# A change to a kernel

A Trainium2 kernel in raw Bass. Each change is traced through the code before it is run; then its result is given, and at the end why.

## The inputs

From the reference program:

~~~python
kernel_name = 'mk_sandwich_d1_jaxref_r2_46a774'
_drawn_inputs = setup_inputs
def setup_inputs(seed: int=0):
    np.random.seed(seed)
    _w = jnp.asarray
    def _L0_attn_setup():
        import jax, jax.numpy as jnp
        import numpy as np
        from jax import lax
        B, T, D, H = (4, 2048, 512, 16)
        d = D // H
        key = jax.random.key(seed)
        k0, k1, k2, k3, k4 = jax.random.split(key, 5)
        s = 1.0 / np.sqrt(D)
        x = jax.random.normal(k0, (B, T, D), dtype=jnp.float32)
        Wv = jax.random.normal(k1, (D, D), dtype=jnp.float32) * s
        Wo = jax.random.normal(k2, (D, D), dtype=jnp.float32) * s
        Wg = jax.random.normal(k3, (H, D), dtype=jnp.float32) * s
        Wb = jax.random.normal(k4, (H, D), dtype=jnp.float32) * s
        return {'x': x, 'Wv': Wv, 'Wo': Wo, 'Wg': Wg, 'Wb': Wb}
    _L0_attn_in = _L0_attn_setup()
    def _L0_ffn_setup():
        import jax, jax.numpy as jnp
        import numpy as np
        LN_EPS = 0.001
        EPS = 1e-05
        QB = 128.0
        def ste_round(x):
            return x + jax.lax.stop_gradient(jnp.round(x) - x)
        key = jax.random.key(seed)
        k1, k2 = jax.random.split(key)
        x = jax.random.normal(k1, (4, 4096, 512), dtype=jnp.float32)
        weight = jax.random.normal(k2, (512, 512), dtype=jnp.float32) * 0.02
        ln_gamma = jnp.ones((512,), dtype=jnp.float32)
        ln_beta = jnp.zeros((512,), dtype=jnp.float32)
        return {'x': x, 'weight': weight, 'ln_gamma': ln_gamma, 'ln_beta': ln_beta}
    _L0_ffn_in = _L0_ffn_setup()
    _d = {'L0_attn_x': _L0_attn_in['x'], 'L0_attn_Wv': _L0_attn_in['Wv'], 'L0_attn_Wo': _L0_attn_in['Wo'], 'L0_attn_Wg': _L0_attn_in['Wg'], 'L0_attn_Wb': _L0_attn_in['Wb'], 'L0_ffn_weight': _L0_ffn_in['weight'], 'L0_ffn_ln_gamma': _L0_ffn_in['ln_gamma'], 'L0_ffn_ln_beta': _L0_ffn_in['ln_beta']}
    _x0 = _d['L0_attn_x']
    _d['L0_attn_x'] = jax.random.normal(jax.random.fold_in(jax.random.key(seed), 1), (4, 4096, 512), dtype=_x0.dtype)
    del _x0
    return _d
def setup_inputs(seed=0):
    import zlib
    import numpy as np
    out = dict(_drawn_inputs(seed))
    spreads = {'L0_ffn_ln_gamma': (1.0, 0.2), 'L0_ffn_ln_beta': (0.0, 0.1)}
    factors = {}
    for name, (base, spread) in spreads.items():
        noise = np.random.default_rng([zlib.crc32(name.encode()), seed]).standard_normal(out[name].shape)
        drawn = base * np.exp(spread * noise) if base else spread * noise
        out[name] = jnp.asarray(drawn.astype(out[name].dtype))
    for name, factor in factors.items():
        out[name] = (out[name] * factor).astype(out[name].dtype)
    return out
~~~

## The kernel

This version passes the check below. Parts that the changes do not touch are left out, as marked.

~~~python
from contextlib import ExitStack
import concourse.bass as bass
from concourse import mybir
ALU = mybir.AluOpType
ACT = mybir.ActivationFunctionType
AX_X = mybir.AxisListType.X
F32 = mybir.dt.float32
F16 = mybir.dt.float16
I32 = mybir.dt.int32
RMAX = bass.bass_isa.ReduceOp.max
RADD = bass.bass_isa.ReduceOp.add
P = 128
B, T, D, H = 4, 4096, 512, 16
HD = D // H
C = P // B
KB = D // P
NT = T // C
BODY = 8
HALF = C // 2
LN_EPS = 1e-5
FFN_LN_EPS = 1e-3
QB, Q_EPS = 128.0, 1e-5
NORM2_MIN = 1e-24
LN_SHIFT = 40
G = 4
NG = NT // G
PARTS3 = ((0, 0), (0, 1), (1, 0))
def setup(nc, io, k):
    with ExitStack() as ctx:
        def sb(name, shape, dt=F32):
            return ctx.enter_context(nc.sbuf_tensor(name, shape, dt))
        def sem(name):
            return ctx.enter_context(nc.semaphore(name))
# ... lines 34 to 48 left out
        banks = [ctx.enter_context(nc.psum_tensor(f"sbank{i}", [P, D], F32)) for i in range(2)]
# ... lines 50 to 58 left out
        def _(sp):
            for n, src in (("v", io["Wv"]), ("o", io["Wo"]), ("f", io["Wf"])):
                sp.dma_start(raw[n][:, :, :], src.rearrange("(k p) n -> p k n", p=P)).then_inc(loaded[n], 16)
            sp.dma_start(raw_g[0:H, :], io["Wb"]).then_inc(loaded["g"], 16)
            sp.dma_start(raw_g[H:2 * H, :], io["Wg"]).then_inc(loaded["g"], 16)
            sp.dma_start(gb_rows[0:KB, :], io["gamma"].rearrange("(k p) -> k p", p=P)).then_inc(loaded["rows"], 16)
            sp.dma_start(gb_rows[KB:2 * KB, :], io["beta"].rearrange("(k p) -> k p", p=P)).then_inc(loaded["rows"], 16)
            for dst, src in ((k["gamma_bc"], io["gamma"]), (k["beta_bc"], io["beta"])):
                sp.dma_start(dst[:, :], src.rearrange("(a n) -> a n", a=1).to_broadcast([P, D])).then_inc(loaded["bc"], 16)
            sp.wait_ge(loaded["bc"], 32)
# ... lines 69 to 173 left out
LAG_LOAD = 12
LAG_STATS = 11
LAG_VAR = 10
LAG_XHAT = 9
LAG_TURN = 9
LAG_NORM = 8
LAG_V = 7
LAG_GRAM = 6
LAG_OUT = -1
LAG_Y = -2
LAG_RES = -3
LAG_STATS2 = -4
LAG_Z = -5
LAG_XN = -6
LAG_MAX = -7
FIRST, LAST = -LAG_LOAD, NT - 1 - LAG_MAX
def attention(nc, io, k):
    with ExitStack() as ctx:
        def sb(name, shape, dt=F32):
            return ctx.enter_context(nc.sbuf_tensor(name, shape, dt))
        def bank(name):
            return ctx.enter_context(nc.psum_tensor(name, [P, D], F32))
        def sem(name):
            return ctx.enter_context(nc.semaphore(name))
        x_in = sb("x_in", [P, 4, D])
        x_res = sb("x_res", [P, 4, D])
# ... lines 200 to 214 left out
        g_exp = sb("g_exp", [P, 2, 2 * H])
        g_den = sb("g_den", [P, 2 * H])
        gates = sb("gates", [P, 8, 2 * H])
        gate = sb("gate", [P, 8, H])
        key = sb("key", [P, 2, D])
        key_t = sb("key_t", [P, 8, H, C])
        key_b = sb("key_b", [P, 8, D])
        b_mask = sb("b_mask", [P, 2, H, C])
        m_t = sb("m_t", [P, 2, H, C])
        sys = sb("sys", [P, 2, C, C])
        prod = sb("prod", [P, 2, HALF * HALF])
        t_t = sb("t_t", [P, 2, 2, H, C])
        rhs = sb("rhs", [P, 2, D])
        err = sb("err", [P, 2, D])
        state = sb("state", [P, 2, D])
        pred = sb("pred", [P, D])
        o_g = sb("o_g", [P, 2, D])
        ot = sb("ot", [P, 2, 2, KB, P], F16)
        y_sum = sb("y_sum", [P, 2])
        y_mean = sb("y_mean", [P, 4, 2])
        y_var = sb("y_var", [P, 2])
        y_sc = sb("y_sc", [P, 2, 4])
        y_n = sb("y_n", [P, 2, D])
        x1 = sb("x1", [P, 4, D])
        z_sum = sb("z_sum", [P, 2])
        z_mean = sb("z_mean", [P, 4, 2])
        z_var = sb("z_var", [P, 2])
        z_sc = sb("z_sc", [P, 2, 5])
        z = sb("z", [P, 2, D])
        xn_g = sb("xn_g", [P, D])
        xn = sb("xn", [P, 2, D])
        ps_xt, ps_ot, ps_v, ps_g = bank("ps_xt"), bank("ps_ot"), bank("ps_v"), bank("ps_g")
        ps_gram, ps_chain, ps_s, ps_y = bank("ps_gram"), bank("ps_chain"), bank("ps_s"), bank("ps_y")
        x_loaded = [sem(f"x_loaded{i}") for i in range(4)]
        res_loaded = [sem(f"res_loaded{i}") for i in range(4)]
        x1_stored = [sem(f"x1_stored{i}") for i in range(4)]
        gate_done = [sem(f"gate_done{i}") for i in range(8)]
        elim_prod = [sem(f"elim_prod{i}") for i in range(2)]
        elim_done = [sem(f"elim_done{i}") for i in range(2)]
        names = """first_gate ln_sums ln_mean ln_var ln_veps ln_rstd ln_scale xhat_done sq_done xt_psum xt_hi xt_lo
            ss_sum ss_done ln_done rn0_done rn_sq rn_half rn_done v_psum g_psum v_done gexp_done gden_done gates_done gate_moved
            key_done keyt_done keyb_done bmask_done gram_psum mt_done
            sys_done diag_done tt_done
            pred_psum rhs_done err_psum err_done s_psum state_done
            pred_done o_done ot_psum ot_hi ot_lo y_psum
            y_sums y_mean y_var y_veps y_rstd y_scale yn_done x1_done
            z_sums z_mean z_var z_gain z_veps z_rstd z_scale z_done z_kept xng_done xn_done max_done""".split()
        s = {n: sem(n) for n in names}
        def spread(a):
            return a.unsqueeze(2).to_broadcast([P, H, HD])
        def heads(a):
            return a.rearrange("p (h e) -> p h e", h=H)
        def on(base, step, lag):
            n = times(base, BODY, step + lag)
            return n, (step + lag) % BODY, not isinstance(n, int) or 0 <= n < NT
        def upto(count):
            return min(count, NT) if isinstance(count, int) else count
        def times(base, many, more):
            return more if base is None else base * many + more
        def wait(eng, semaphore, count):
            if not isinstance(count, int) or count > 0:
                eng.wait_ge(semaphore, count)
        def quads(base, step, lag):
            return times(base, BODY // 4, (step + lag) // 4)
        def eights(base, step, lag):
            return times(base, BODY // 8, (step + lag) // 8)
        def run(eng, step):
            turns = (NT - LAG_LOAD) // BODY
            for j in range(FIRST, BODY):
                step(None, j)
            with eng.Fori(1, turns) as base:
                for i in range(BODY):
                    step(base, i)
            for j in range(turns * BODY, LAST + 1):
                step(None, j)
        def later(l, part):
            def at(ring):
                return xt[:, ring % 4, part, :, :].rearrange("p k (b t) -> p k b t", b=B)
            return (at(l + 3)[:, :, :, C - 1:C], at(l)[:, :, :, 0:C - 1],
                    ps_xt[:, :].rearrange("p (k b t) -> p k b t", k=KB, b=B))
        block = ctx.enter_context(nc.Block())
        def rows(t, base, step, lag):
            return t[:, bass.ds(times(base, BODY * C, (step + lag) * C), C), :]
        def tile(t, ring):
            return t[:, ring, :]
        @block.sync
        def _(sp):
            def step(base, j):
                n, l, live = on(base, j, LAG_LOAD)
                if live:
                    wait(sp, s["xhat_done"], n - 3)
                    wait(sp, s["sq_done"], n - 3)
                    wait(sp, s["ln_sums"], n - 3)
                    sp.dma_start(tile(x_in, l % 4), rows(io["x"], base, j, LAG_LOAD)).then_inc(x_loaded[l % 4], 16)
                n, l, live = on(base, j, LAG_GRAM)
                if live:
                    wait(sp, s["gates_done"], n + 1)
                    sp.dma_start(gate[1:P, l, :], gates[0:P - 1, l, H:2 * H]).then_inc(s["gate_moved"], 16)
                    wait(sp, s["gate_moved"], n * 16 + 16)
                    if isinstance(n, int) and n == 0:
                        sp.wait_ge(s["first_gate"], 1)
                    sp.dma_start(gate[0:P:C, l, :], gates[C - 1:P:C, (l - 1) % 8, H:2 * H]).then_inc(gate_done[l], 16)
                n, l, live = on(base, j, 0)
                if live:
                    wait(sp, s["x1_done"], n - 3)
                    sp.dma_start(tile(x_res, l % 4), rows(io["x"], base, j, 0)).then_inc(res_loaded[l % 4], 16)
                n, l, live = on(base, j, LAG_STATS2)
                if live:
                    wait(sp, s["x1_done"], n + 1)
                    sp.dma_start(k["x1_dram"][bass.ds(n, 1), :, :].rearrange("a p d -> (a p) d"),
                                 x1[:, l % 4, :]).then_inc(x1_stored[l % 4], 16)
# ... lines 326 to 329 left out
        def _(pool):
            pool.memset(state[:, 0, :], 0.0).then_inc(s["state_done"], 1)
            pool.memset(gates[:, BODY - 1, :], 0.0).then_inc(s["first_gate"], 1)
            def step(base, j):
# ... lines 334 to 362 left out
                if live:
                    wait(pool, s["gates_done"], n + 1)
                    wait(pool, s["mt_done"], n - 1)
                    wait(pool, s["s_psum"], n - 7)
                    beta = gates[:, l, 0:H]
                    pool.tensor_tensor(b_mask[:, l % 2, :, :], spread(beta),
                                       k["neg_mask"][:, :].unsqueeze(1).to_broadcast([P, H, C]), ALU.mult).then_inc(s["bmask_done"], 1)
                    pool.tensor_tensor(heads(key_b[:, l, :]), heads(key[:, l % 2, :]), spread(beta),
                                       ALU.mult).then_inc(s["keyb_done"], 1)
                n, l, live = on(base, j, LAG_RES)
                if live:
                    wait(pool, s["y_var"], n + 1)
                    wait(pool, s["yn_done"], n - 1)
                    sc = y_sc[:, l % 2, :]
                    pool.tensor_tensor(sc[:, 2:3], y_var[:, l % 2:l % 2 + 1], k["attn_eps"][:, :], ALU.add).then_inc(s["y_veps"], 1)
                    wait(pool, s["y_veps"], n + 1)
                    pool.tensor_tensor(sc[:, 0:1], sc[:, 2:3], k["neg_half"][:, :], ALU.pow).then_inc(s["y_rstd"], 1)
                    wait(pool, s["y_rstd"], n + 1)
                    pool.tensor_tensor(sc[:, 1:2], y_mean[:, l % 4, 0:1], sc[:, 0:1], ALU.mult).then_inc(s["y_scale"], 1)
                n, l, live = on(base, j, LAG_V)
                if live:
                    wait(pool, s["rn_done"], n + 1)
                    wait(pool, s["keyt_done"], n - 1)
                    wait(pool, s["keyb_done"], n - 1)
                    pool.tensor_tensor(heads(key[:, l % 2, :]), heads(x_hat[:, l % 4, :]), spread(rn[:, l % 2, :]),
                                       ALU.mult).then_inc(s["key_done"], 1)
                n, l, live = on(base, j, LAG_Z)
                if live:
                    wait(pool, s["z_var"], n + 1)
                    wait(pool, s["z_done"], n - 1)
                    sc = z_sc[:, l % 2, :]
                    pool.tensor_tensor(sc[:, 2:3], z_var[:, l % 2:l % 2 + 1], k["z_gain"][:, :], ALU.mult).then_inc(s["z_gain"], 1)
                    wait(pool, s["z_gain"], n + 1)
                    pool.tensor_tensor(sc[:, 3:4], sc[:, 2:3], k["z_eps"][:, :], ALU.add).then_inc(s["z_veps"], 1)
                    wait(pool, s["z_veps"], n + 1)
                    pool.tensor_tensor(sc[:, 0:1], sc[:, 3:4], k["neg_half"][:, :], ALU.pow).then_inc(s["z_rstd"], 1)
                    wait(pool, s["z_rstd"], n + 1)
                    pool.tensor_tensor(sc[:, 1:2], z_mean[:, l % 4, 0:1], sc[:, 0:1], ALU.mult).then_inc(s["z_scale"], 1)
                    wait(pool, s["z_scale"], n + 1)
                    pool.tensor_copy(k["z_scale"][:, bass.ds(n * 2, 2)], sc[:, 0:2]).then_inc(s["z_kept"], 1)
                n, l, live = on(base, j, LAG_XN)
                if live:
                    wait(pool, s["z_done"], n + 1)
                    wait(pool, s["xn_done"], n)
                    pool.tensor_tensor(xn_g[:, :], z[:, l % 2, :], k["gamma_bc"][:, :], ALU.mult).then_inc(s["xng_done"], 1)
                    wait(pool, s["xng_done"], n + 1)
                    wait(pool, s["max_done"], n - 1)
                    pool.tensor_tensor(xn[:, l % 2, :], xn_g[:, :], k["beta_bc"][:, :], ALU.add).then_inc(s["xn_done"], 1)
                n, l, live = on(base, j, LAG_RES)
                if live:
                    wait(pool, s["yn_done"], n + 1)
                    pool.wait_ge(res_loaded[l % 4], quads(base, j, LAG_RES) * 16 + 16)
                    if not isinstance(n, int) or n >= 4:
                        pool.wait_ge(x1_stored[l % 4], quads(base, j, LAG_RES) * 16)
                    wait(pool, s["z_done"], n - 3)
                    pool.tensor_tensor(x1[:, l % 4, :], y_n[:, l % 2, :], x_res[:, l % 4, :], ALU.add).then_inc(s["x1_done"], 1)
                n, l, live = on(base, j, 0)
                if live:
                    wait(pool, s["err_done"], n + 1)
                    wait(pool, s["o_done"], n)
                    pool.tensor_tensor(pred[:, :], val[:, l, :], err[:, l % 2, :], ALU.subtract).then_inc(s["pred_done"], 1)
                    wait(pool, s["pred_done"], n + 1)
# ... lines 425 to 430 left out
        def _(act):
            def step(base, j):
                n, l, live = on(base, j, LAG_RES)
                if live:
                    wait(act, s["y_psum"], n + 1)
                    wait(act, s["y_sums"], n)
                    wait(act, s["y_mean"], n - 1)
                    nc.scalar.activation(unread["y", "sum"][:, :], ps_y[:, :], ACT.Copy,
                                         accum_out=y_sum[:, l % 2:l % 2 + 1]).then_inc(s["y_sums"], 1)
                n, l, live = on(base, j, LAG_STATS2)
                if live:
# ... lines 442 to 475 left out
                if live:
                    wait(act, s["ln_scale"], n + 1)
                    act.wait_ge(x_loaded[l % 4], quads(base, j, LAG_XHAT) * 16 + 16)
                    wait(act, s["xt_psum"], n - 3)
                    wait(act, s["key_done"], n - 3)
                    sc = ln_sc[:, l % 2, :]
                    nc.scalar.activation(x_hat[:, l % 4, :], x_in[:, l % 4, :], ACT.Identity,
                                         scale=sc[:, 0:1], bias=sc[:, 1:2]).then_inc(s["xhat_done"], 1)
                    wait(act, s["ss_sum"], n - 1)
                    nc.scalar.activation(x_sq[:, l % 2, :], x_in[:, l % 4, :], ACT.Square,
                                         scale=sc[:, 0:1], bias=sc[:, 1:2]).then_inc(s["sq_done"], 1)
                n, l, live = on(base, j, LAG_NORM)
                if live:
                    wait(act, s["ss_done"], n + 1)
                    wait(act, s["rn0_done"], n)
                    nc.scalar.activation(ss_ln[:, :], ss[:, l % 2, :], ACT.Ln, scale=float(2 ** LN_SHIFT)).then_inc(s["ln_done"], 1)
                    wait(act, s["ln_done"], n + 1)
                    wait(act, s["rn_done"], n - 1)
                    nc.scalar.activation(rn0[:, l % 2, :], ss_ln[:, :], ACT.Exp, scale=-0.5,
                                         bias=k["rn_bias"][:, 0:1]).then_inc(s["rn0_done"], 1)
                n, l, live = on(base, j, LAG_RES)
                if live:
                    wait(act, s["y_scale"], n + 1)
                    wait(act, s["x1_done"], n - 1)
                    sc = y_sc[:, l % 2, :]
                    nc.scalar.activation(y_n[:, l % 2, :], ps_y[:, :], ACT.Identity,
                                         scale=sc[:, 0:1], bias=sc[:, 1:2]).then_inc(s["yn_done"], 1)
                n, l, live = on(base, j, LAG_Z)
                if live:
                    wait(act, s["z_scale"], n + 1)
                    wait(act, s["xng_done"], n - 1)
                    wait(act, s["x1_done"], n + 1)
                    sc = z_sc[:, l % 2, :]
                    nc.scalar.activation(z[:, l % 2, :], x1[:, l % 4, :], ACT.Identity,
                                         scale=sc[:, 0:1], bias=sc[:, 1:2]).then_inc(s["z_done"], 1)
                n, l, live = on(base, j, LAG_V)
                if live:
                    wait(act, s["v_psum"], n + 1)
                    wait(act, s["o_done"], n - 7)
                    wait(act, s["rhs_done"], n - 7)
                    nc.scalar.activation(val[:, l, :], ps_v[:, :], ACT.Copy).then_inc(s["v_done"], 1)
                n, l, live = on(base, j, 0)
                if live:
# ... lines 519 to 549 left out
        def _(dve):
            def pair(base, j, ahead):
                q = j // 2 + ahead
                return times(base, BODY // 2, q), base is not None or 0 <= q < NT // 2, q % 2, times(base, BODY // 4, q // 2)
            def systems(base, j):
                q, live, r, _ = pair(base, j, 2)
                if live and j % 2 == 0:
                    wait(dve, s["mt_done"], q * 2 + 2)
                    wait(dve, s["tt_done"], q - 1)
                    dve.transpose(sys[:, r, :, :], m_t[:, :, :, :].rearrange("p a h i -> p i (a h)")).then_inc(s["sys_done"], 1)
            def diagonal(base, j):
                q, live, r, _ = pair(base, j, 2)
                if live and j % 2 == 0:
                    dve.wait_ge(s["sys_done"], q + 1)
                    flat = sys[:, r, :, :].rearrange("p i k -> p (i k)")
                    dve.memset(flat[:, 0:C * C:C + 1], 1.0).then_inc(s["diag_done"], 1)
            def solve(base, j, part):
                lo, hi = (1, 8) if j % 2 == 0 else (8, HALF)
                mine = range(lo + (hi - lo) * part // 3, lo + (hi - lo) * (part + 1) // 3)
                for c in mine:
                    old, young = (pair(base, j, 1), c + HALF - 1), (pair(base, j, 2), c)
                    for (q, live, r, before), c in (old, young):
                        if not live:
                            continue
                        shape = [P, C - 1 - c, c]
                        tmp = prod[:, r, 0:(C - 1 - c) * c].rearrange("p (i k) -> p i k", k=c)
                        if c == 1:
                            dve.wait_ge(s["diag_done"], q + 1)
                        else:
                            dve.wait_ge(elim_done[r], before * (C - 2) + (c - 1))
                        dve.tensor_tensor(tmp, sys[:, r, c + 1:C, c:c + 1].to_broadcast(shape),
                                          sys[:, r, c:c + 1, 0:c].to_broadcast(shape), ALU.mult).then_inc(elim_prod[r], 1)
                    for (q, live, r, before), c in (old, young):
                        if not live:
                            continue
                        dst = sys[:, r, c + 1:C, 0:c]
                        tmp = prod[:, r, 0:(C - 1 - c) * c].rearrange("p (i k) -> p i k", k=c)
                        dve.wait_ge(elim_prod[r], before * (C - 2) + c)
                        dve.tensor_tensor(dst, dst, tmp, ALU.add).then_inc(elim_done[r], 1)
            def solved(base, j):
                q, live, r, before = pair(base, j, 1)
                if live and j % 2 == 1:
                    dve.wait_ge(elim_done[r], before * (C - 2) + (C - 2))
                    wait(dve, s["err_psum"], q * 2 - 2)
                    dve.transpose(t_t[:, r, :, :, :].rearrange("p a h i -> p i (a h)"), sys[:, r, :, :]).then_inc(s["tt_done"], 1)
            def step(base, j):
                n, l, live = on(base, j, LAG_GRAM)
                if live:
                    wait(dve, s["key_done"], n + 1)
                    wait(dve, s["pred_psum"], n - 7)
                    wait(dve, s["gram_psum"], n - 7)
                    dve.transpose(key_t[:, l, :, :], heads(key[:, l % 2, :])).then_inc(s["keyt_done"], 1)
                n, l, live = on(base, j, 0)
                if live:
                    wait(dve, s["pred_psum"], n + 1)
                    wait(dve, s["v_done"], n + 1)
                    wait(dve, s["err_psum"], n - 1)
                    dve.tensor_tensor(rhs[:, l % 2, :], val[:, l, :], ps_chain[:, :], ALU.subtract).then_inc(s["rhs_done"], 1)
# ... lines 608 to 617 left out
                if k_live:
                    wait(dve, s["sq_done"], m + 1)
                    wait(dve, s["ss_done"], m)
                    dve.tensor_reduce(ss_raw[:, :], heads(x_sq[:, k_l % 2, :]), AX_X, ALU.add).then_inc(s["ss_sum"], 1)
                if live:
                    wait(dve, s["rn_sq"], n + 1)
# ... lines 624 to 626 left out
                if k_live:
                    wait(dve, s["ss_sum"], m + 1)
                    wait(dve, s["ln_done"], m - 1)
                    wait(dve, s["rn_half"], m - 1)
                    dve.tensor_scalar(ss[:, k_l % 2, :], ss_raw[:, :], NORM2_MIN, None, ALU.max).then_inc(s["ss_done"], 1)
                if live:
                    wait(dve, s["rn_half"], n + 1)
                    wait(dve, s["key_done"], n - 1)
                    dve.scalar_tensor_tensor(out=rn[:, l % 2, :], in0=t[:, 1, :], scalar=1.5, in1=y,
                                             op0=ALU.add, op1=ALU.mult).then_inc(s["rn_done"], 1)
                solve(base, j, 1)
                o, o_l, o_live = on(base, j, LAG_OUT)
                if o_live:
                    wait(dve, s["ot_hi"], o + 1)
                    wait(dve, s["y_psum"], o - 1)
                    dve.tensor_tensor(ot[:, o_l % 2, 1, :, :].rearrange("p k t -> p (k t)"), ps_ot[:, :],
                                      ot[:, o_l % 2, 0, :, :].rearrange("p k t -> p (k t)"), ALU.subtract).then_inc(s["ot_lo"], 1)
                n, l, live = on(base, j, LAG_TURN)
                if live:
                    wait(dve, s["xt_hi"], n + 1)
                    wait(dve, s["g_psum"], n - 3)
                    (last_hi, most_hi, src), (last, most, _) = later(l, 0), later(l, 1)
                    dve.tensor_tensor(last, src[:, :, :, 0:1], last_hi, ALU.subtract)
                    dve.tensor_tensor(most, src[:, :, :, 1:C], most_hi, ALU.subtract).then_inc(s["xt_lo"], 1)
                n, l, live = on(base, j, LAG_V)
                if live:
                    wait(dve, s["gexp_done"], n + 1)
                    wait(dve, s["gates_done"], n)
                    dve.tensor_scalar(g_den[:, :], g_exp[:, l % 2, :], 1.0, None, ALU.add).then_inc(s["gden_done"], 1)
                m, m_l, m_live = on(base, j, LAG_GRAM)
                if m_live:
                    wait(dve, s["gram_psum"], m + 1)
                    wait(dve, s["bmask_done"], m + 1)
                    wait(dve, s["sys_done"], times(base, BODY // 2, (j + LAG_GRAM) // 2))
                    flat = m_t[:, m_l % 2, :, :].rearrange("p h i -> p (h i)")
                    dve.tensor_tensor(flat, ps_gram[:, :], b_mask[:, m_l % 2, :, :].rearrange("p h i -> p (h i)"),
                                      ALU.mult).then_inc(s["mt_done"], 1)
                if live:
                    wait(dve, s["gden_done"], n + 1)
                    wait(dve, gate_done[(l + 1) % 8], eights(base, j, LAG_V + 1) * 16)
                    wait(dve, s["keyb_done"], n - 7)
                    wait(dve, s["o_done"], n - 7)
                    dve.reciprocal(gates[:, l, :], g_den[:, :]).then_inc(s["gates_done"], 1)
                solve(base, j, 2)
                n, l, live = on(base, j, LAG_MAX)
                if live:
                    wait(dve, s["xn_done"], n + 1)
                    dve.tensor_reduce(k["row_max"][:, bass.ds(n, 1)], xn[:, l % 2, :], AX_X, ALU.max,
                                      apply_absolute_value=True).then_inc(s["max_done"], 1)
                solved(base, j)
            run(dve, step)
        @block.tensor
        def _(pe):
            def blocks():
                for h in range(H):
                    for b in range(B):
                        yield h, slice(C * b, C * b + C), slice(HD * h, HD * h + HD)
            def chain_ready(base, j):
                n, l, live = on(base, j, 0)
                if live:
                    wait(pe, s["state_done"], n + 1)
                    wait(pe, s["keyt_done"], n + 1)
            def error_ready(base, j):
                n, l, live = on(base, j, 0)
                if live:
                    wait(pe, s["tt_done"], times(base, BODY // 2, j // 2 + 1))
                    wait(pe, s["rhs_done"], n + 1)
            def gram_ready(base, j):
                n, l, live = on(base, j, LAG_GRAM)
                if live:
                    wait(pe, s["mt_done"], n)
                    wait(pe, s["keyt_done"], n + 1)
            def update_ready(base, j):
                n, l, live = on(base, j, 0)
                if live:
                    wait(pe, s["keyb_done"], n + 1)
                    wait(pe, s["err_done"], n + 1)
            def project(out, lhs, weights, steps):
                for i in steps:
                    kb, (a, w) = i // 3, PARTS3[i % 3]
                    last = pe.matmul(out, lhs[:, a, kb, :], weights[:, w, kb, :], start=(i == 0), stop=(i == 3 * KB - 1))
                return last
            WHOLE = 3 * KB
            PART = WHOLE // 2
            def step(base, j):
# ... lines 712 to 727 left out
                if live:
                    for h, q, e in blocks():
                        last = pe.matmul(ps_gram[q, e], key_t[q, l, h, :], key_t[q, l, h, :], start=True, stop=True)
                    last.then_inc(s["gram_psum"], 1)
                if v_live:
                    project(ps_v[:, :], xt[:, v_l % 4], k["wv"], range(PART, WHOLE - 1))
                error_ready(base, j)
                if v_live:
                    project(ps_v[:, :], xt[:, v_l % 4], k["wv"], range(WHOLE - 1, WHOLE)).then_inc(s["v_psum"], 1)
                n, l, live = on(base, j, 0)
                if live:
# ... lines 739 to 744 left out
                    wait(pe, s["o_done"], n + 1)
                    for kb in range(KB):
                        last = pe.transpose(ps_ot[:, P * kb:P * kb + P], o_g[:, l % 2, P * kb:P * kb + P], k["ident"][:, :])
                    last.then_inc(s["ot_psum"], 1)
                n, l, live = on(base, j, LAG_TURN)
                if live:
                    wait(pe, s["xt_lo"], n)
                    wait(pe, s["xhat_done"], n + 1)
                    for kb in range(KB):
                        last = pe.transpose(ps_xt[:, P * kb:P * kb + P], x_hat[:, l % 4, P * kb:P * kb + P], k["ident"][:, :])
                    last.then_inc(s["xt_psum"], 1)
                if v_live:
                    wait(pe, s["gexp_done"], v)
                    project(ps_g[:, 0:2 * H], xt[:, v_l % 4], k["wgb"], range(WHOLE)).then_inc(s["g_psum"], 1)
                y, y_l, y_live = on(base, j, LAG_Y)
                if y_live:
                    wait(pe, s["yn_done"], y)
                    wait(pe, s["ot_lo"], y + 1)
                    project(ps_y[:, :], ot[:, y_l % 2], k["wo"], range(PART - 1))
                update_ready(base, j)
                if y_live:
                    project(ps_y[:, :], ot[:, y_l % 2], k["wo"], range(PART - 1, PART))
                n, l, live = on(base, j, 0)
# ... lines 768 to 772 left out
                if y_live:
                    project(ps_y[:, :], ot[:, y_l % 2], k["wo"], range(PART, WHOLE - 1))
                    chain_ready(base, j + 1)
                    project(ps_y[:, :], ot[:, y_l % 2], k["wo"], range(WHOLE - 1, WHOLE)).then_inc(s["y_psum"], 1)
            run(pe, step)
FLAG_LOAD = 5
FLAG_Z = 3
FLAG_T = 2
FLAG_CLIP = 1
FBODY = 8
def feed_forward(nc, io, k):
    with ExitStack() as ctx:
        def sb(name, shape, dt=F32):
            return ctx.enter_context(nc.sbuf_tensor(name, shape, dt))
        def sem(name):
            return ctx.enter_context(nc.semaphore(name))
# ... lines 789 to 797 left out
        x1 = sb("f_x1", [P, FBODY, G, D])
        sc = sb("f_sc", [P, 2, G, 2])
# ... lines 800 to 810 left out
        ps_z = [ctx.enter_context(nc.psum_tensor(f"ps_z{i}", [P, G * P], F32)) for i in range(KB)]
        ps_f = [ctx.enter_context(nc.psum_tensor(f"ps_f{i}", [P, D], F32)) for i in range(G)]
# ... lines 813 to 817 left out
        def run(eng, step):
            for j in range(-FLAG_LOAD, FBODY):
                step(None, j)
            with eng.Fori(1, NG // FBODY - 1) as base:
                for i in range(FBODY):
                    step(base, i)
            for j in range(NG - FBODY, NG + 1):
                step(None, j)
        def on(base, step, lag):
            g = step + lag if base is None else base * FBODY + (step + lag)
            return g, (step + lag) % FBODY, not isinstance(g, int) or 0 <= g < NG
        def wait(eng, semaphore, count):
            if not isinstance(count, int) or count > 0:
                eng.wait_ge(semaphore, count)
# ... lines 832 to 834 left out
            def step(base, j):
                g, r, live = on(base, j, FLAG_LOAD)
                if live:
                    wait(sp, s["f_res"], (g - (FBODY - 1)) * G)
                    sp.dma_start(x1[:, r, :, :], k["x1_dram"][bass.ds(g * G, G), :, :].rearrange("g p d -> p g d"))\
                      .then_inc(loaded[r], 16)
                g, r, live = on(base, j, -1)
                if live:
                    sp.wait_ge(s["f_res"], g * G + G)
                    for b in range(B):
                        dst = io["out"][b, bass.ds(g * G * C, G * C), :].rearrange("(g t) d -> t g d", g=G)
                        sp.dma_start(dst, res[C * b:C * b + C, r % 2, :, :]).then_inc(stored[r % 2], 16)
# ... lines 847 to 875 left out
            def step(base, j):
                half(base, j, -1, 1)
                half(base, j, 0, 0)
# ... lines 879 to 882 left out
            def inputs(base, j, blocks):
                g, r, live = on(base, j, FLAG_T)
                for kb in blocks if live else ():
                    act.wait_ge(s["f_zt"], g * KB + (kb + 1))
                    if kb == 0:
                        wait(act, s["f_clip"], g)
                    nc.scalar.activation(u[:, kb, :], ps_z[kb][:, :], ACT.Identity, scale=gb[:, kb:kb + 1],
                                         bias=gb[:, KB + kb:KB + kb + 1]).then_inc(s["f_u"], 1)
            def outputs(base, j, lag, q):
                g, r, live = on(base, j, lag)
                for i in (2 * q, 2 * q + 1) if live else ():
                    if i == 2 * q:
                        act.wait_ge(s["f_ysc"], g * 2 + (q + 1))
                    wait(act, s["f_res"], (g - 1) * G + (i + 1))
                    nc.scalar.activation(yn[:, i, :], ps_f[i][:, :], ACT.Identity, scale=ysc[:, r % 2, i, 0:1],
                                         bias=ysc[:, r % 2, i, 1:2]).then_inc(s["f_yn"], 1)
            def step(base, j):
                outputs(base, j, -1, 1)
                g, r, live = on(base, j, FLAG_CLIP)
                if live:
                    act.wait_ge(s["f_clip"], g + 1)
                    wait(act, s["f_y"], (g - 1) * G)
                    nc.scalar.activation(xq[:, r % 2, 0, :, :], uc[:, :, :], ACT.Copy).then_inc(s["f_hi"], 1)
                inputs(base, j, (0, 1))
                outputs(base, j, 0, 0)
                inputs(base, j, (2, 3))
# ... lines 909 to 911 left out
            dve.tensor_reduce(top[:, :], k["row_max"][:, :], AX_X, ALU.max).then_inc(s["f_rowtop"], 1)
# ... lines 913 to 925 left out
            def sums(base, j, lag, i):
                g, r, live = on(base, j, lag)
                if live:
                    dve.wait_ge(s["f_y"], g * G + (i + 1))
                    wait(dve, s["f_ysc"], g * 2 - 2)
                    wait(dve, s["f_stats"], (g - 1) * G + (i + 1))
                    dve.bn_stats(raw[:, i, :], ps_f[i][:, :]).then_inc(s["f_sums"], 1)
            def summed(base, j, lag, i):
                g, r, live = on(base, j, lag)
                if live:
                    dve.wait_ge(s["f_sums"], g * G + (i + 1))
            def stats(base, j, lag, i):
                g, r, live = on(base, j, lag)
                if live:
                    dve.bn_aggr(mv[:, r % 2, i, :], raw[:, i, :]).then_inc(s["f_stats"], 1)
            def norm(base, j, tiles):
                g, r, live = on(base, j, FLAG_Z)
                for i in tiles if live else ():
                    if i == 0:
                        dve.wait_ge(loaded[r], (g - r) * (16 // FBODY) + 16)
                        wait(dve, s["f_zt"], (g - 1) * KB)
                        dve.wait_ge(s["f_sc"], g + 1)
                    dve.tensor_scalar(z[:, r % 2, i, :], x1[:, r, i, :], sc[:, r % 2, i, 0:1], sc[:, r % 2, i, 1:2],
                                      ALU.mult, ALU.add).then_inc(s["f_z"], 1)
            def step(base, j):
                sums(base, j, -1, 3)
                summed(base, j, -1, 3)
                g, r, live = on(base, j, FLAG_Z)
                if live:
                    wait(dve, s["f_z"], (g - 1) * G)
                    dve.tensor_copy(sc[:, r % 2, :, :].rearrange("p g c -> p (g c)"),
                                    k["z_scale"][:, bass.ds(g * (2 * G), 2 * G)]).then_inc(s["f_sc"], 1)
                stats(base, j, -1, 2)
                stats(base, j, -1, 3)
                g, r, live = on(base, j, FLAG_CLIP)
                if live:
                    dve.wait_ge(s["f_u"], g * KB + KB)
                    wait(dve, s["f_lo"], g)
                    wait(dve, s["f_hi"], g)
                    dve.tensor_scalar(uc[:, :, :], u[:, :, :], QB - Q_EPS, -(QB - Q_EPS), ALU.min, ALU.max).then_inc(s["f_clip"], 1)
                sums(base, j, 0, 0)
                norm(base, j, (0, 1, 2))
                sums(base, j, 0, 1)
                summed(base, j, 0, 1)
                norm(base, j, (3,))
                stats(base, j, 0, 0)
                stats(base, j, 0, 1)
                if live:
                    dve.wait_ge(s["f_hi"], g + 1)
                    wait(dve, s["f_y"], (g - 1) * G)
                    dve.tensor_tensor(xq[:, r % 2, 1, :, :], uc[:, :, :], xq[:, r % 2, 0, :, :], ALU.subtract).then_inc(s["f_lo"], 1)
                sums(base, j, 0, 2)
# ... lines 978 to 980 left out
            def turn(base, j, kb):
                g, r, live = on(base, j, FLAG_T)
                if live:
                    if kb == 0:
                        pe.wait_ge(s["f_z"], g * G + G)
                    wait(pe, s["f_u"], (g - 1) * KB + (kb + 1))
                    for i in range(G):
                        last = pe.transpose(ps_z[kb][:, P * i:P * i + P], z[:, r % 2, i, P * kb:P * kb + P], k["ident"][:, :])
                    last.then_inc(s["f_zt"], 1)
            def step(base, j):
                g, r, live = on(base, j, 0)
                for i in range(G):
                    if live:
                        if i == 0:
                            pe.wait_ge(s["f_lo"], g + 1)
                        wait(pe, s["f_yn"], (g - 1) * G + (i + 1))
                        for m in range(2 * KB):
                            kb, a = m // 2, m % 2
                            last = pe.matmul(ps_f[i][:, :], xq[:, r % 2, a, kb, P * i:P * i + P], k["wq"][:, kb, :],
                                             start=(m == 0), stop=(m == 2 * KB - 1))
                        last.then_inc(s["f_y"], 1)
                    turn(base, j, i)
            run(pe, step)
def build(nc, x, Wv, Wo, Wg, Wb, Wf, gamma, beta, out):
    io = dict(x=x, Wv=Wv, Wo=Wo, Wg=Wg, Wb=Wb, Wf=Wf, gamma=gamma, beta=beta, out=out)
    with ExitStack() as ctx:
        def sb(name, shape, dt=F32):
            return ctx.enter_context(nc.sbuf_tensor(name, shape, dt))
        k = dict(
# ... lines 1010 to 1017 left out
            row_max=sb("row_max", [P, NT]),
            x1_dram=nc.dram_tensor("x1_scratch", (NT, P, D), F32).ap(),
# ... lines 1020 to 1023 left out
_INS = ["L0_attn_x", "L0_attn_Wv", "L0_attn_Wo", "L0_attn_Wg", "L0_attn_Wb", "L0_ffn_weight", "L0_ffn_ln_gamma", "L0_ffn_ln_beta"]
def kernel(**inputs):
# ... lines 1026 to 1031 left out
    for name in _INS:
        a = _np.ascontiguousarray(inputs[name])
        arrays[f"in_{name}"] = a
        args.append(nc.dram_tensor(f"in_{name}", a.shape, _mybir.dt.from_np(a.dtype), kind="ExternalInput").ap())
    out = nc.dram_tensor("out_0", (B, T, D), F32, kind="ExternalOutput").ap()
# ... lines 1037 to 1040 left out
~~~

## The check

Each version is built for the chip and then run in the instruction-level simulator with its race detector on. The run must end, and the outputs must be finite and agree with the reference within bounds. A version can fail by a data race, a semaphore race, a deadlock, NaN or inf, wrong values, a read of memory that it has not written, or a refusal by the build. The simulator fills memory that was never written with NaN and refuses most reads of bytes that still belong to an earlier tile.

## Change 1, to the kernel above

~~~diff
--- before.py
+++ after.py
@@ -222,7 +222,6 @@
         b_mask = sb("b_mask", [P, 2, H, C])
         m_t = sb("m_t", [P, 2, H, C])
         sys = sb("sys", [P, 2, C, C])
-        prod = sb("prod", [P, 2, HALF * HALF])
         t_t = sb("t_t", [P, 2, 2, H, C])
         rhs = sb("rhs", [P, 2, D])
         err = sb("err", [P, 2, D])
@@ -234,7 +233,7 @@
         y_mean = sb("y_mean", [P, 4, 2])
         y_var = sb("y_var", [P, 2])
         y_sc = sb("y_sc", [P, 2, 4])
-        y_n = sb("y_n", [P, 2, D])
+        x_shift = sb("x_shift", [P, 2, D])
         x1 = sb("x1", [P, 4, D])
         z_sum = sb("z_sum", [P, 2])
         z_mean = sb("z_mean", [P, 4, 2])
@@ -245,6 +244,8 @@
         xn = sb("xn", [P, 2, D])
         ps_xt, ps_ot, ps_v, ps_g = bank("ps_xt"), bank("ps_ot"), bank("ps_v"), bank("ps_g")
         ps_gram, ps_chain, ps_s, ps_y = bank("ps_gram"), bank("ps_chain"), bank("ps_s"), bank("ps_y")
+        most = (HALF - 1) * HALF
+        prod = ps_g[:, 2 * H:2 * H + 2 * most].rearrange("p (r n) -> p r n", r=2)
         x_loaded = [sem(f"x_loaded{i}") for i in range(4)]
         res_loaded = [sem(f"res_loaded{i}") for i in range(4)]
         x1_stored = [sem(f"x1_stored{i}") for i in range(4)]
@@ -257,7 +258,7 @@
             sys_done diag_done tt_done
             pred_psum rhs_done err_psum err_done s_psum state_done
             pred_done o_done ot_psum ot_hi ot_lo y_psum
-            y_sums y_mean y_var y_veps y_rstd y_scale yn_done x1_done
+            y_sums y_mean y_var y_veps y_rstd y_scale shift_done x1_done
             z_sums z_mean z_var z_gain z_veps z_rstd z_scale z_done z_kept xng_done xn_done max_done""".split()
         s = {n: sem(n) for n in names}
         def spread(a):
@@ -372,7 +373,7 @@
                 n, l, live = on(base, j, LAG_RES)
                 if live:
                     wait(pool, s["y_var"], n + 1)
-                    wait(pool, s["yn_done"], n - 1)
+                    wait(pool, s["x1_done"], n - 1)
                     sc = y_sc[:, l % 2, :]
                     pool.tensor_tensor(sc[:, 2:3], y_var[:, l % 2:l % 2 + 1], k["attn_eps"][:, :], ALU.add).then_inc(s["y_veps"], 1)
                     wait(pool, s["y_veps"], n + 1)
@@ -408,14 +409,6 @@
                     wait(pool, s["xng_done"], n + 1)
                     wait(pool, s["max_done"], n - 1)
                     pool.tensor_tensor(xn[:, l % 2, :], xn_g[:, :], k["beta_bc"][:, :], ALU.add).then_inc(s["xn_done"], 1)
-                n, l, live = on(base, j, LAG_RES)
-                if live:
-                    wait(pool, s["yn_done"], n + 1)
-                    pool.wait_ge(res_loaded[l % 4], quads(base, j, LAG_RES) * 16 + 16)
-                    if not isinstance(n, int) or n >= 4:
-                        pool.wait_ge(x1_stored[l % 4], quads(base, j, LAG_RES) * 16)
-                    wait(pool, s["z_done"], n - 3)
-                    pool.tensor_tensor(x1[:, l % 4, :], y_n[:, l % 2, :], x_res[:, l % 4, :], ALU.add).then_inc(s["x1_done"], 1)
                 n, l, live = on(base, j, 0)
                 if live:
                     wait(pool, s["err_done"], n + 1)
@@ -495,11 +488,11 @@
                                          bias=k["rn_bias"][:, 0:1]).then_inc(s["rn0_done"], 1)
                 n, l, live = on(base, j, LAG_RES)
                 if live:
+                    act.wait_ge(res_loaded[l % 4], quads(base, j, LAG_RES) * 16 + 16)
+                    wait(act, s["x1_done"], n - 1)
                     wait(act, s["y_scale"], n + 1)
-                    wait(act, s["x1_done"], n - 1)
-                    sc = y_sc[:, l % 2, :]
-                    nc.scalar.activation(y_n[:, l % 2, :], ps_y[:, :], ACT.Identity,
-                                         scale=sc[:, 0:1], bias=sc[:, 1:2]).then_inc(s["yn_done"], 1)
+                    nc.scalar.activation(x_shift[:, l % 2, :], x_res[:, l % 4, :], ACT.Identity,
+                                         bias=y_sc[:, l % 2, 1:2]).then_inc(s["shift_done"], 1)
                 n, l, live = on(base, j, LAG_Z)
                 if live:
                     wait(act, s["z_scale"], n + 1)
@@ -635,6 +628,14 @@
                     dve.scalar_tensor_tensor(out=rn[:, l % 2, :], in0=t[:, 1, :], scalar=1.5, in1=y,
                                              op0=ALU.add, op1=ALU.mult).then_inc(s["rn_done"], 1)
                 solve(base, j, 1)
+                n, l, live = on(base, j, LAG_RES)
+                if live:
+                    wait(dve, s["z_done"], n - 3)
+                    if not isinstance(n, int) or n >= 4:
+                        dve.wait_ge(x1_stored[l % 4], quads(base, j, LAG_RES) * 16)
+                    wait(dve, s["shift_done"], n + 1)
+                    dve.scalar_tensor_tensor(out=x1[:, l % 4, :], in0=ps_y[:, :], scalar=y_sc[:, l % 2, 0:1], in1=x_shift[:, l % 2, :],
+                                             op0=ALU.mult, op1=ALU.add).then_inc(s["x1_done"], 1)
                 o, o_l, o_live = on(base, j, LAG_OUT)
                 if o_live:
                     wait(dve, s["ot_hi"], o + 1)
@@ -758,7 +759,7 @@
                     project(ps_g[:, 0:2 * H], xt[:, v_l % 4], k["wgb"], range(WHOLE)).then_inc(s["g_psum"], 1)
                 y, y_l, y_live = on(base, j, LAG_Y)
                 if y_live:
-                    wait(pe, s["yn_done"], y)
+                    wait(pe, s["x1_done"], y)
                     wait(pe, s["ot_lo"], y + 1)
                     project(ps_y[:, :], ot[:, y_l % 2], k["wo"], range(PART - 1))
                 update_ready(base, j)
~~~

### Trace

**Step 1. The hunks.**
- H1: the SBUF tensor `prod` [P, 2, 256] is removed.
- H2: `y_n` is replaced by `x_shift` [P, 2, D], same size.
- H3: `most = 15*16 = 240`; `prod` becomes a view of PSUM bank `ps_g`, columns 32 to 511, split r=2.
- H4: semaphore `yn_done` is replaced by `shift_done`.
- H5: the GpSimd write of `y_sc` waits on `x1_done >= n-1` in place of `yn_done`.
- H6: the GpSimd block that wrote `x1` is removed, with its four waits.
- H7: ScalarE writes `x_shift = x_res + y_sc[1]`, waits on `res_loaded`, `x1_done`, `y_scale`, and increments `shift_done`.
- H8: VectorE writes `x1 = ps_y * y_sc[0] + x_shift` and increments `x1_done`.
- H9: the TensorE `ps_y` projection waits on `x1_done >= y`.

**Step 2. Does `prod` fit?** C = 32, HALF = 16. The scratch size is (31-c)*c. Young c runs 1..15 and old c runs 16..30. The maximum is at c = 15 (16*15 = 240) and c = 16 (15*16 = 240), so 240 per ring is enough. The view spans 32 + 480 = 512 columns, exactly the bank. Ring 0 holds columns 32..271 and ring 1 holds 272..511. No access goes out of bounds.

**Step 3. Are the `prod` operands legal?** The product has two SBUF inputs from `sys` and an fp32 PSUM output, a 4-byte write. The add `dve.tensor_tensor(dst, dst, tmp, ALU.add)` has one PSUM input. The Trainium skill, page "PSUM — Partial Sum Buffer", allows VectorE at most one tensor input from PSUM, so this is within the rule. Each `tmp` is written under the name `prod` before the add, ordered by `dve.wait_ge(elim_prod[r], before * (C - 2) + c)`. The matmul with `start=True` into `ps_g[:, 0:32]` clears bits, not data, so the `prod` values survive it.

**Step 4. Who else uses the bank `ps_g`?** TensorE runs `project(ps_g[:, 0:2 * H], ...).then_inc(s["g_psum"], 1)` at lag `LAG_V = 7`, over all 128 partitions. Before it stand `wait(pe, s["gexp_done"], v)` and the earlier waits of the step. `prod` also spans all 128 partitions, so every quadrant of the bank is shared. The same PSUM page states that two different engines on one bank and quadrant at once collide even on disjoint columns, and that PSUM must be guarded by bank and not by address. The question: does any wait keep VectorE's `solve` apart from TensorE's write to `ps_g`?

**Step 5. First trips by hand.** `solve` first has a live pair at j = -4: young q = -2 + 2 = 0. There lo, hi = 1, 8. Part 1 covers c = 3, 4 and part 2 covers c = 5, 6, 7.
- TensorE at j = -4 projects tile v = 3 into `ps_g`.
- Printed TensorE waits on VectorE semaphores in that step: `gram_ready` for tile 2 (`mt_done >= 2`, `keyt_done >= 3`), and `xt_lo >= 5` for the turn of tile n = 5. `error_ready` is not live for j < 0.
- `keyt_done = 3` is raised by the first VectorE instruction of step -4. `mt_done = 2` and `xt_lo = 5` (tile 4) are raised in step -5.
- So TensorE's write comes only after the start of VectorE's step -4, and nothing places it after `solve(base, -4, 1)`.

In the other direction, `solve` waits only on `diag_done`, `elim_done` and `elim_prod`, all VectorE semaphores. The printed VectorE waits ahead of part 1 include `key_done`, `gram_psum`, `sq_done`, `rn_sq`, `ss_sum`, `ln_done` and `rn_half`. None of them implies `g_psum >= 4`. The first that can is `wait(dve, s["gexp_done"], n + 1)` with n = 3, which comes after `solve(base, j, 1)`. The preceding `wait(dve, s["g_psum"], n - 3)` with n = 5 asks only for 2. So the part-1 accesses to `prod` at j = -4 are unordered with the 12 matmuls into the same bank.

**Step 6. Part 2 and later trips.** Part 2 at step j follows `gexp_done >= j+8`, and so follows the matmuls of tile j+7, provided that the exp waits on `g_psum`. The ScalarE reader that raises `gexp_done`, and the call of part 0, are in lines left out. Against the next write, tile j+8, TensorE waits on `keyt_done` from the start of VectorE's step j+1. That increment is on completion of an instruction queued after part 2. In a middle trip, j = 60 and v = 67, `error_ready` adds `rhs_done >= 61`, which VectorE raises before part 1. Part 1 is still unordered with the write. The last write is v = 127 at j = 120, where the old pair q = 61 is live, and the exposure is the same. The conflict exists in every step from -4 to 120.

**Step 7. Waits lost with H6.** `res_loaded` moves to ScalarE, which now reads `x_res`. `x1_stored` and `z_done >= n-3` move to VectorE, which now writes `x1`. `yn_done` becomes `shift_done >= n+1`. For n = 4, at j = 7, `quads` = (7-3)//4 = 1, so the wait is `x1_stored[0] >= 16`, the store of tile 0. The other readers of `x1` at `LAG_STATS2` are left out.

**Step 8. Reuse of the rings.**
- `x_res[l%4]`: SP waits on `x1_done >= n-3`, which is tile n-4's VectorE op. That op waited on `shift_done`, so the ScalarE read is complete.
- `x_shift[l%2]`: ScalarE waits on `x1_done >= n-1`, the reader of tile n-2.
- `y_sc[l%2]`: GpSimd waits on the same count, which covers both the VectorE and the ScalarE reader.
- VectorE's read of `y_sc[0:1]` follows `shift_done`, then `y_scale`, then `y_rstd`.

All four close on a named wait.

**Step 9. `ps_y`.** VectorE's new read follows `shift_done`, `y_scale` and `wait(pool, s["y_var"], n + 1)`. The writer of `y_var` is left out. TensorE's next group y waits on `x1_done >= y`, which is tile y-1's read. The operands are one PSUM tensor, one SBUF tensor and an SBUF pointer scalar, all from partition 0, which is legal. The value is y*rstd + (x + bias), the old sum regrouped.

**Step 10. A cycle?** TensorE at step j needs `x1_done >= j-2`, which is tile j-3, raised by VectorE at step j after part 1. Before that point VectorE needs `pred_psum >= j+1`; its matmuls are not among the printed lines that follow this wait. VectorE's `y_psum >= o-1 = j-2` comes from TensorE's step j-1. ScalarE's shift at step j needs GpSimd's `y_scale` and SP's load of tile j-3, issued at step j-3. `z_done >= j-6` is tile j-7, from step j-2. The printed lines form no cycle.

**Step 11. Weighing.** The residual rewrite (H2, H4 to H9) closes on its waits. H1 and H3 put VectorE scratch into the bank that TensorE writes in every step, with no semaphore between part 1 of `solve` and the `ps_g` matmuls. The missing order first appears at j = -4, before any changed residual code is live, and repeats in each step up to 120. The columns are disjoint, so a pass would require the detector to go by address alone. The forecast is a PSUM bank conflict on `ps_g`, reported as a data race.

Verdict before the run: it fails with a data race (chance of passing: 14 in 100).

### Result

The version failed with a data race.

~~~text
PsumBankConflict: PSUM bank conflict (core 0): PE WRITE(ps_g) and the earlier DVE WRITE(ps_g) both use PSUM bank 3, partitions 0-31, and nothing orders them: the earlier instruction is DVE instruction #70 and engine PE is only synchronized with DVE instructions through #67.
Prior Instruction I-4937 : DVE TensorTensor wait:S[diag_done]>=1 out=[dt.float32@ps_g_set+32:[[512, 128], [1, 30]]] in=[dt.float32@sys_set+65:[[2048, 128], [32, 30]], dt.float32@sys_set+32:[[2048, 128], [0, 30], [1, 1]]] op=AluOpType.mult  update:S[elim_prod0]++1
Current Instruction I-9006 :  PE Matmult wait:S[gexp_done]>=3 out=[dt.float32@ps_g_set:[[512, 128], [1, 32]]] in=[dt.float16@wgb_set:[[256, 128], [1, 32]], dt.float16@xt_set+3072:[[4096, 128], [1, 128]]] start_tensor_calc=True stop_tensor_calc=False tile_size=(128, 128) tile_position=(0, 0) 
~~~

## Trying a fix

Steps 4 and 5 found this conflict. `gexp_done>=3` gives v = 3, j = -4; DVE #70 is ring 0's c = 1 product at column 32, thus part 0, beside part 1. The `prod` view set it off; TensorE must wait for part 1's last young add.

~~~diff
--- before.py
+++ after.py
@@ -756,4 +756,7 @@
                     last.then_inc(s["xt_psum"], 1)
                 if v_live:
+                    q = j // 2 + 2
+                    if q >= 0:
+                        pe.wait_ge(elim_done[q % 2], times(base, BODY // 4, q // 2) * (C - 2) + (4 if j % 2 == 0 else 12))
                     wait(pe, s["gexp_done"], v)
                     project(ps_g[:, 0:2 * H], xt[:, v_l % 4], k["wgb"], range(WHOLE)).then_inc(s["g_psum"], 1)
~~~

Part 1 ends at young c = 4 in even steps and 12 in odd ones, so the wait covers parts 0 and 1; part 2 already follows `gexp_done`. No product outlives its part. The young pair is live from j = -4 to 123, past the last projection at j = 120. The new risk is a cycle: part 1 needs `rn_sq` and `rn_half`, whose left-out producers likely need nothing from this projection. A hidden conflict elsewhere remains possible. Chance of passing: 83 in 100.

The patched version passed the check.

The pass bears out the cause, and no cycle appeared, though the forecast guessed at left-out producers of `rn_sq` and `rn_half`. The wait cures the fault: parts 0 and 1 end before the `ps_g` projection, and `gexp_done` holds back part 2. That the instruction which raises `gexp_done` itself waits for the projection is on left-out lines, so this half rests on them and on the pass. The patch gives up the overlap of parts 0 and 1 with the projection and keeps the whole change, `prod` in `ps_g` included. The patched version was not run on a chip.

## Why change 1 failed

The rule that decides the case is in the Trainium skill, page "PSUM — Partial Sum Buffer": two engines must be kept apart per bank and quadrant, whatever the address. In the original kernel `prod` lay in SBUF, so these lines shared no bank and needed no wait.

By that page an overlap on a chip raises `PSUM_COLLISION` and mostly drops the VectorE write; not run.

The trace in hindsight. Step 4 decided it by asking who else uses `ps_g`, and step 5 placed the first conflict at j = -4, v = 3. Both hold.

Step 5 followed part 1 (c = 3, 4). The reported write belongs to part 0, whose call step 6 noted as left out; the cause is the same. Step 5's list of VectorE waits ahead of part 1 leaves out, among others, the printed wait on `ss_done`, and the `gram_psum` wait that it lists is skipped at j = -4, where its count is -5; none of this changes the conclusion. Step 5 took the argument of the unprinted `gram_ready` call as given, and steps 6, 7, 9 and 10 rested partly on left-out lines. The run reports the conflict at j = -4 only, so its return in each step up to 120 is not shown by it.

The result settles step 11's doubt: the detector goes by bank and quadrant. The patched version passed with the residual rewrite as change 1 left it, so no second fault showed there.

To carry over. When a scratch tensor moves into spare columns of a PSUM bank, list every other engine that touches that bank in the same quadrants and find a semaphore chain that orders each new access against each of theirs. Disjoint columns in the same quadrant give no separation.
